# A change to a kernel

A Trainium2 kernel in raw Bass. Each change is traced through the code before it is run; then its result is given, and at the end why.

## The inputs

From the reference program:

~~~python
kernel_name = 'mk_gnn_resnorm_d4_gnn_r16_a645b5'
~~~

The reference program's inputs, by name, type and shape:

~~~text
x: float32 [3125, 64]
src: int32 [100000]
dst: int32 [100000]
edge_attr_4: float32 [100000, 4]
edge_type_9: int32 [100000]
node_vec: float32 [3125]
L0_gnn_Wq: float32 [64, 64]
L0_gnn_bq: float32 [64]
L0_gnn_Wk: float32 [64, 64]
L0_gnn_bk: float32 [64]
L0_gnn_Wv: float32 [64, 64]
L0_gnn_bv: float32 [64]
L0_gnn_Wo: float32 [64, 64]
L0_gnn_bo: float32 [64]
L0_gnn_Wf: float32 [64, 64]
L0_gnn_bf: float32 [64]
L0_gnn_gamma: float32 [64]
L0_gnn_beta: float32 [64]
L1_gnn_W: float32 [64, 64]
L1_gnn_We: float32 [3, 64]
L1_gnn_be: float32 [64]
L1_gnn_Wpre: float32 [192, 64]
L1_gnn_bpre: float32 [64]
L1_gnn_Wpost: float32 [832, 64]
L1_gnn_bpost: float32 [64]
L1_gnn_Wih: float32 [64, 192]
L1_gnn_bih: float32 [192]
L1_gnn_Whh: float32 [64, 192]
L1_gnn_bhh: float32 [192]
L2_gnn_W1a: float32 [64, 128]
L2_gnn_b1a: float32 [128]
L2_gnn_W1b: float32 [128, 128]
L2_gnn_b1b: float32 [128]
L2_gnn_W2a: float32 [128, 128]
L2_gnn_b2a: float32 [128]
L2_gnn_W2b: float32 [128, 128]
L2_gnn_b2b: float32 [128]
L2_gnn_Wlin: float32 [128, 64]
L2_gnn_blin: float32 [64]
L3_gnn_weights: float32 [3, 18, 64, 64]
L3_gnn_biases: float32 [3, 18, 64]
~~~

## The kernel

This version passes the check below. Parts that the changes do not touch are left out, as marked.

~~~python
from contextlib import ExitStack, nullcontext
import concourse.bass as bass
from concourse import mybir
F32 = mybir.dt.float32
BF16 = mybir.dt.bfloat16
I32 = mybir.dt.int32
I16 = mybir.dt.int16
U8 = mybir.dt.uint8
ALU = mybir.AluOpType
ACT = mybir.ActivationFunctionType
X_AXIS = mybir.AxisListType.X
P = 128
N, E, C, R = 3125, 100000, 64, 9
NB = 25
NP = NB * P
NV = N // NB
HEADS, HD = 4, 16
SLOTS = 16
# ... lines 19 to 36 left out
GROUPS = [list(range(g, min(g + 4, NB))) for g in range(0, NB, 4)]
BIASED = 7
PAIRS = [list(range(g, min(g + 2, NB))) for g in range(0, NB, 2)]
def build(nc, a, out):
# ... lines 41 to 57 left out
    with ExitStack() as ctx:
        sb = lambda name, shape, dt=F32: ctx.enter_context(nc.sbuf_tensor(name, shape, dt))
        sem = lambda name: ctx.enter_context(nc.semaphore(name))
        arena = sb("arena", [P, 26600])
        def at(off, parts, *shape, dt=F32):
            n = 1
            for s in shape:
                n *= s
            v = arena[0:parts, off:off + n]
            if dt != F32:
                v = v.bitcast(dt)
            if len(shape) == 2:
                v = v.rearrange("p (a b) -> p a b", b=shape[1])
            if len(shape) == 3:
                v = v.rearrange("p (a b c) -> p a b c", b=shape[1], c=shape[2])
            return v
# ... lines 74 to 89 left out
        G = [at(0, P, SLOTS, KV), at(GBUF, P, SLOTS, KV)]
# ... lines 91 to 107 left out
        hh = [at(4160 + 4240 * u, P, SLOTS, 2 * C) for u in range(2)]
# ... lines 109 to 112 left out
        sR = at(23700, P, NB, C)
        agg = at(7296, P, NB, 4, C)
        aggT = [at(4992 + 9 * P * h, P, 9 * P) for h in range(2)]
        gates = [at(14100 + 9 * 4 * C * c, P, 9, 4 * C) for c in range(3)]
        scrC = at(21100, P, 9, C)
# ... lines 118 to 129 left out
        T1 = sb("T1", [P, NP])
        T2 = sb("T2", [P, NP])
# ... lines 132 to 134 left out
        xN = sb("xN", [P, NB, C])
# ... lines 136 to 197 left out
        small = sb("small", [P, 24, NB])
# ... lines 199 to 211 left out
        totF = sb("totF", [P, 2])
        nv = sb("nv", [P, NB])
# ... lines 214 to 219 stand in the diff
        Wabm = sb("Wabm", [C + 1, 3 * C])
        Wedge = sb("Wedge", [C, C])
        WeT = sb("WeT", [C, 4])
        WeB = at(16250, C, 4, P)
# ... lines 224 to 231 stand in the diff
        W2b = sb("W2b", [P, 2 * C])
        bcol = sb("bcol", [P, 4])
# ... lines 234 to 237 left out
        tp = ctx.enter_context(nc.psum_tensor("tp", [P, 2, 512], F32))
        mm = ctx.enter_context(nc.psum_tensor("mm", [P, 2, 512], F32))
        l3 = ctx.enter_context(nc.psum_tensor("l3", [P, 3, 512], F32))
        hist = ctx.enter_context(nc.psum_tensor("hist", [P, 512], F32))
# ... lines 242 to 252 left out
        tp_full, tp_evac = sem("tp_full"), sem("tp_evac")
        mm_full, mm_evac = sem("mm_full"), sem("mm_evac")
        act_q, act_r = sem("act_q"), sem("act_r")
# ... lines 256 to 258 left out
        x_done, X1A, X1, X2, X3 = sem("x_done"), 1, 2, 3, 4
        sums_done, WV, AGG, OUT = sem("sums_done"), 1, 2, 5
# ... lines 261 to 282 left out
            sem(n) for n in ("pack_in", "pack_split", "pack_cast", "at_stored"))
        edges_counted, edges_known = sem("edges_counted"), sem("edges_known")
# ... lines 285 to 290 stand in the diff
        attrs_in = [sem(f"attrs_in{u}") for u in range(2)]
        h_ready, hmin_ready = sem("h_ready"), sem("hmin_ready")
# ... lines 293 to 311 left out
        def aligned(engine, begin, end):
            return nc.Fori(begin, end, engines=bass.OrderedEngineSet([engine.engine]),
# ... lines 314 to 333 stand in the diff
        chunk = [at(16250 + 1250 * u, P, EW, dt=I32) for u in range(2)]
        junk_sort = at(18750, P, EW)
# ... lines 336 to 341 left out
        WMAX = 128 * (NB - 1) + 64 + 32 + SLOTS
# ... lines 343 to 345 left out
        rel_banks = [l3[:, 0], l3[:, 1], l3[:, 2], hist[:], tp[:, 1]]
# ... lines 347 to 349 left out
        for p in range((NB + 1) // 2):
            for turn in range(3):
                for side in range(min(2, NB - 2 * p)):
                    n = 2 * turn + side
                    k = n % 3 if p < LATE else (6 * (p - LATE) + (n if 2 * p + 1 < NB else turn)) % 5
                    bank_of[p, turn, side], user_in_front[p, turn, side] = k, in_bank.get(k)
# ... lines 356 to 361 stand in the diff
        a_un3 = a_un[:, 0:6 * GW].rearrange("p (k h c) -> p h k c", h=2, c=GW)
        pack_sb = T1[:, NP // 2:NP // 2 + GW].bitcast(I32)
        even_sb = T1[:, NP // 2 + GW:NP // 2 + 2 * GW].bitcast(I32)
        odd_sb = T1[:, NP // 2 + 2 * GW:NP // 2 + 3 * GW].bitcast(I32)
        top_sb = at(12640, P, P, dt=I32)
        digits_of = lambda t: t.bitcast(U8).rearrange("p (c k) -> p k c", k=4)
        (K_, CNT_, START_, END_, DEG_, BIN_, BLKMAX_, RANK_, PER_, RB_, DEGR_, PTR_, REM_, MAXD_, NIT_, ZP_,
         SAFE_, HAS_, RATIO_, MU_, VAR_, STD_, LOGD_, CNTT_) = range(24)
        S = lambda k: small[:, k, :]
        SI = lambda k: smallI[:, k, :]
        def bc(ap2, n):
            return ap2.unsqueeze(2).to_broadcast([ap2.shape[0], ap2.shape[1], n])
# ... lines 374 to 376 left out
        def _(sp):
            dma = sp.dma_start
            row = lambda v: v.rearrange("(a n) -> a n", a=1)
# ... lines 380 to 386 left out
            sp.wait_ge(pads_clear, 1)
            dma(xN[0:NV], a["x"].rearrange("(p b) c -> p b c", b=NB)).then_inc(x_in, 16)
            dma(nv[0:NV], a["node_vec"].rearrange("(p b) -> p b", b=NB)).then_inc(x_in, 16)
            sp.wait_ge(unsorted_known, 1)
            flag = sp.value_load(unsorted[0:1, 0:1], min_val=0, max_val=1)
            with sp.If(flag > 0):
                with sp.Fori(0, EP // 2) as i:
                    for u in range(2):
                        sp.wait_ge(chunk_used, 2 * i + u + 1)
                        dma(chunk[u], dst_rows[bass.ds(2 * i + u, 1)].to_broadcast([P, EW])).then_inc(chunk_in[u], 16)
                sp.wait_ge(counts_done, 1)
                dma(ptr_tab.rearrange("(p b) -> p b", b=NB), S(START_)).then_inc(ptr_set, 16)
                sp.wait_ge(sort_out, 48 * EW)
                dma(dst_sb, sorted_dst.rearrange("(p n) a -> p (n a)", p=EP)).then_inc(resorted, 16)
                dma(rec_sb, sorted_rec.rearrange("(p n) c -> p n c", p=EP)).then_inc(resorted, 16)
            sp.wait_ge(dst_final, 1)
            dma(dst_tab.rearrange("(p n) -> p n", p=EP), dst_sb).then_inc(dst_out, 16)
            sp.wait_ge(tmin_cast, 1)
            dma(tmin_tab.rearrange("(p n) -> p n", p=EP), tmin_small).then_inc(tmin_out, 16)
            sp.wait_ge(tmin_out, 16)
# ... lines 407 to 423 left out
            sp.wait_ge(steps_out, 16)
            dma(stepW[:], row(step_tab)).then_inc(steps_in, 16)
            sp.wait_ge(info_out, 16 * NB)
# ... lines 427 to 429 left out
            for b in range(NB):
                sp.wait_ge(at_ready, b + 2)
# ... lines 432 to 439 left out
            for u in range(2):
                sp.wait_ge(lin_out[u], 16 * (pairs + 1))
# ... lines 442 to 445 left out
            for k, part in enumerate(B_PARTS):
                sp.wait_ge(ab_done, k + 1)
                dma(b_rows[:, part[0]:part[-1] + 1], sR[:, part[0]:part[-1] + 1]).then_inc(b_out, 16)
            sp.wait_ge(at_out, 16 * (NB + 1))
            def load_step(i, u):
                sp.wait_ge(index_used, 2 * i + u + 1)
                load_index(i + 1, u)
                sp.wait_ge(hmin_ready, 2 * i + u + 2)
                load_attrs(i + 1, u)
            with aligned(sp, 0, HI) as i:
                sp.wait_ge(pack_split, i + 1)
# ... lines 457 to 459 left out
            with sp.Fori(HI, pairs - 1) as i:
                for u in range(2):
                    load_step(i, u)
            sp.wait_ge(hist_done, 1)
            dma(cnt_tab.rearrange("(p b) c -> p b c", b=NB),
                histo[:].rearrange("p (b c) -> p b c", c=R)).then_inc(hist_out, 16)
            sp.wait_ge(at_stored, 16 * (NB + 1))
            sp.wait_ge(sums_done, AGG)
# ... lines 468 to 475 stand in the diff
        @block.gpsimd
        def _(pool):
# ... lines 478 to 493 left out
            pool.drain()
# ... lines 495 to 641 left out
        def _(pe):
            ring = {"tp": 0, "mm": 0}
            def transpose_group(aps):
# ... lines 645 to 647 left out
                for j, ap in enumerate(aps):
                    last = pe.transpose(tp[0:ap.shape[1], k % 2, j * P:(j + 1) * P], ap, ident[:])
# ... lines 650 to 655 left out
            def product_group(parts):
                k = ring["mm"]
                if k >= 2:
                    pe.wait_ge(mm_evac, k - 1)
                for rows, cols, terms in parts:
                    for t, (l, r) in enumerate(terms):
                        last = pe.matmul(mm[0:rows, k % 2, cols[0]:cols[1]], l, r,
                                         start=(t == 0), stop=(t == len(terms) - 1))
                last.then_inc(mm_full, 1)
                ring["mm"] = k + 1
            cols = lambda b: slice(b * P, (b + 1) * P)
# ... lines 667 to 710 left out
            def count_slots(hot):
                for j in range(4):
                    last = pe.matmul(l3[:, 0, :], identB[:], hot[:, j], start=False, stop=True, skip_group_check=True)
                return last
            def transpose_counts(done):
                pe.wait_ge(at_ready, done)
                pe.wait_ge(a_copied, done)
                for c in range(GW // P):
                    last = pe.transpose(tp[:, 0, c * P:(c + 1) * P], packed[:, c * P:(c + 1) * P], ident[:])
# ... lines 720 to 727 left out
            def count_types(n, g, u):
                pe.wait_ge(hist_oh, g + 2)
                for j in range(8):
                    last = pe.matmul(hist[:, 0:NB * R], oh_lo[:, u, :, j], oh_hi[n][u][:, :, j],
# ... lines 732 to 773 left out
            pe.wait_ge(mm_evac, ring["mm"])
            a_and_root = Wabm[:].rearrange("k (t c) -> k t c", c=C)[:, 0:3:2]
            for half, done, parts in zip(HALVES, (X1A, X1), (B_PARTS[0:2], B_PARTS[2:])):
                pe.wait_ge(x_done, done)
                for g in half:
                    transpose_group([x1R[:, b] for b in g])
                pe.wait_ge(tp_evac, ring["tp"])
# ... lines 781 to 786 left out
            def step1(i, u, with_hist):
# ... lines 788 to 792 left out
                for j in range(2):
                    last = pe.matmul(mm[:, j, :], eaT[u], Wslots[:, 8 * j:8 * j + 8].rearrange("p s c -> p (s c)"),
                                     start=True, stop=True)
                last.then_inc(edge_terms, 1)
                if with_hist:
                    count_types(1, 2 * i + u + 2 * HI, u)
            pe.wait_ge(mm_evac, ring["mm"])
# ... lines 800 to 807 left out
            pe.wait_ge(edges_counted, 1)
            pe.matmul(l3[:, 2, 0:1], ones[:], totF[:, 0:1], start=True, stop=True).then_inc(edges_known, 1)
# ... lines 810 to 820 stand in the diff
                                    [(aggT[h][:, cols(b - lo)], Wagg[:, h].rearrange("p a c -> p (a c)"))
                                     for h in range(2)])
                                   for j, b in enumerate(g)])
            def transpose_out(c):
# ... lines 825 to 854 stand in the diff
                pe.wait_ge(at_in[n % 5], 16 * (n // 5 + 1))
                if n >= 4:
                    pe.wait_ge(conv_evac, NB * c + b - depth + 1)
            def conv_terms(c, b, lo, hi):
                parts = parts3 if c else parts2
                w = parts.shape[2] * parts.shape[3]
                n = NB * c + b
                for t in range(lo, hi):
                    last = pe.matmul(conv_banks[c][b % len(conv_banks[c])][:, 0:w], atL[n % 5][:, cols(t)],
                                     parts[:, t].rearrange("p k c -> p (k c)"), start=(t == 0), stop=(t == NB - 1))
                if hi == NB:
                    last.then_inc(conv_full, 1)
# ... lines 867 to 872 left out
            def first_a(gi):
                pe.wait_ge(tp_evac, zT[gi])
                product_group([(P, (0, P * len(GROUPS[gi])), [(W1a[:], T1[0:C, span(GROUPS[gi])])])])
            def first_b(gi):
                pe.wait_ge(mm_evac, MM_MLP[0] + 2 * gi + 1)
                n = len(GROUPS[gi])
                product_group([(P, (0, P * n), [(W1b[:], ring2(0, gi, n))])])
            def first_h(gi):
                pe.wait_ge(mm_evac, MM_MLP[0] + 2 * gi + 2)
                transpose_group([hT[:, cols(b)] for b in GROUPS[gi]])
            def second_z(gi):
                pe.wait_ge(z_done, NG + gi + 1)
                pe.wait_ge(tp_evac, ring["tp"])
                for j, b in enumerate(GROUPS[gi]):
                    last = pe.transpose(tp[:, 0, j * P:(j + 1) * P], h1R[:, b], ident[:])
                last.then_inc(tp_full, 1)
                ring["tp"] += 1
                zT[gi] = ring["tp"]
            def second_a(gi):
                pe.wait_ge(tp_evac, zT[gi])
                n = len(GROUPS[gi])
                product_group([(P, (0, P * n), [(W2a[:], ring2(0, gi, n))])])
            def second_b(gi):
                pe.wait_ge(mm_evac, MM_MLP[1] + 3 * gi + 1)
# ... lines 897 to 903 left out
            def third_x(gi):
                pe.wait_ge(x_done, X2 + gi + 1)
                pe.wait_ge(tp_evac, ring["tp"])
                for j, b in enumerate(GROUPS[gi][::2]):
                    n = min(2, NB - b)
                    last = pe.transpose(tp[0:C * n, 0, j * P:(j + 1) * P],
                                        x1R[:, b:b + n].rearrange("p b c -> p (b c)"), ident[:])
                last.then_inc(tp_full, 1)
                ring["tp"] += 1
                hTs[gi] = ring["tp"]
            def bias_terms():
                w = 2 * R
                pe.wait_ge(counts_ready, 1)
                for q in range(4):
                    lo, hi = BIASED * q, min(BIASED * (q + 1), NB)
                    last = pe.transpose(l3[0:w * (hi - lo), 2, q * P:(q + 1) * P],
                                        cntR[:, lo:hi].rearrange("p b a r -> p (b a r)"), ident[:])
                last.then_inc(cntT_full, 1)
# ... lines 922 to 932 left out
            def relations(p, turn):
                if turn == 0 and p % 2 == 0:
                    pe.wait_ge(tp_evac, hTs[p // 2])
# ... lines 936 to 944 left out
                for side in range(min(2, NB - 2 * p)):
                    rows = slice(C * side, C * (side + 1))
                    pe.matmul(rel_banks[bank_of[p, turn, side]][:, 0:6 * C], T1[rows, cols(p)],
                              Wsixths[rows, SIXTH[turn] // 6].rearrange("k n r -> k (n r)"),
# ... lines 949 to 958 stand in the diff
                for b in range(NB):
                    if conv and b >= FIRST:
                        conv_begin(0, b)
                        conv_terms(0, b, 0, NB)
                    for gi, g in enumerate(GROUPS):
# ... lines 964 to 973 left out
                if conv:
                    conv_begin(1, 0)
                    pe.wait_ge(parts_ready, 4)
# ... lines 977 to 979 left out
                if conv:
                    pe.wait_ge(parts_ready, 5)
# ... lines 982 to 984 left out
                if conv:
                    pe.wait_ge(parts_ready, 6)
                head(8, 12)
                first_b(NG - 1)
                if conv:
                    pe.wait_ge(parts_ready, 7)
                head(12, 16)
                first_h(NG - 1)
                for gi in range(4, NG):
                    if conv:
                        pe.wait_ge(parts_ready, gi + 4)
                    head(GROUPS[gi][0], GROUPS[gi][-1] + 1)
                for s in range(NB):
                    tail = conv and s > 0
                    if tail:
                        if s == 1:
                            pe.wait_ge(tp_evac, TP_H1)
# ... lines 1002 to 1053 left out
        def _(act):
            row = lambda v: v.rearrange("(a n) -> a n", a=1)
            ring = {"tp": 0, "mm": 0, "q": 0}
            def copy_transposed(dst, n, width):
                k = ring["tp"]
                act.wait_ge(tp_full, k + 1)
                act.activation(dst, tp[0:width, k % 2, 0:n], ACT.Copy).then_inc(tp_evac, 1)
                ring["tp"] = k + 1
# ... lines 1062 to 1064 left out
            def asked():
                act.wait_ge(act_q, ring["q"] + 1)
                ring["q"] += 1
            n = 0
            def w(dst, src):
                nonlocal n
                act.dma_start(dst, src).then_inc(w_in, 16)
                n += 1
            row = lambda v: v.rearrange("(a n) -> a n", a=1)
# ... lines 1074 to 1078 left out
            w(W1[:], a["L1_gnn_W"])
# ... lines 1080 to 1082 left out
            w(Wabm[C:C + 1, 2 * C:], row(a["L1_gnn_bpost"]))
            w(Wedge[:], a["L1_gnn_Wpre"][2 * C:, :])
            for k in range(3):
                w(WeT[:, 1 + k:2 + k], a["L1_gnn_We"][k, :].rearrange("(n a) -> n a", a=1))
            w(WeT[:, 0:1], a["L1_gnn_be"].rearrange("(n a) -> n a", a=1))
# ... lines 1088 to 1096 stand in the diff
                w(bcol[:, j:j + 1], a["L2_gnn_" + k].rearrange("(n a) -> n a", a=1))
            for j, k in enumerate(("L0_gnn_gamma", "L0_gnn_beta", "L1_gnn_bpre", "L2_gnn_blin")):
                w(rowsB[:, j], row(a[k]).to_broadcast([P, C]))
            w(Wrel[0:C], a["L3_gnn_weights"][2].rearrange("r k n -> k r n"))
            assert n == NW
            copy_all(T1, C)
            copy_transposed(W1T, C, C)
            act.wait_ge(x_in, 32)
            act.activation(nv[:], nv[:], ACT.Ln, bias=ones[:, 0:1], accum_out=lsum[:, 0:1]).then_inc(edge_full, 1)
            k = 1 + len(PAIRS)
            act.wait_ge(mm_full, k + 1)
            act.activation(Wabm[0:C], mm[0:C, k % 2, 0:3 * C], ACT.Copy).then_inc(mm_evac, 1)
            def copy_counts(done):
                act.wait_ge(at_full, done)
                act.activation(packed, l3[:, 0, :], ACT.Copy).then_inc(a_copied, 1)
            def copy_tiles(done):
                act.wait_ge(at_out, 16 * done)
                act.wait_ge(at_full, done + 1)
                act.activation(atS, tp[:, 0, :], ACT.Copy).then_inc(at_ready, 1)
            act.wait_ge(steps_in, 16)
            act.drain().then_inc(at_ready, 1)
            act.drain().then_inc(at_out, 16)
            offset = act.alloc_register("window_offset")
            asked_for = act.alloc_register("windows_asked")
            def to_step(g):
                last = act.value_load(stepW[0:1, bass.ds(g - 1, 1)], min_val=0, max_val=WMAX)
# ... lines 1123 to 1138 left out
            with aligned(act, 0, pairs) as i:
                for u in range(2):
# ... lines 1141 to 1152 left out
                    for j in range(0, 4, 2):
# ... lines 1154 to 1156 left out
                        for k in range(2):
                            last = act.activation(onehotA[:, j + k], distance[k], ACT.Relu,
# ... lines 1159 to 1171 left out
            def std(lo=0, hi=NB):
                asked()
                act.activation(S(STD_)[:, lo:hi], S(VAR_)[:, lo:hi], ACT.Sqrt, bias=epsb[:], scale=1.0 / C).then_inc(
                    act_r, 1)
            MM_A = 2 + len(PAIRS) + len(GROUPS)
            def take_b(k):
                part = B_PARTS[k]
                bank = MM_A + k + (3 if k >= 2 else 0)
# ... lines 1180 to 1184 left out
            def take_a(gi):
                g = GROUPS[gi]
                bank = MM_A + gi + (2 if gi < 3 else 4)
                s = slice(g[0], g[-1] + 1)
                v = mm[:, bank % 2].rearrange("p (b c) -> p b c", c=2 * C)[:, 0:len(g)]
                act.wait_ge(mm_full, bank + 1)
                act.activation(aR[:, s], v[:, :, 0:C], ACT.Copy)
                act.activation(mpR[:, s], v[:, :, C:], ACT.Copy).then_inc(mm_evac, 1)
# ... lines 1193 to 1195 left out
            first, second = ((half[0][0], half[-1][-1] + 1) for half in HALVES)
# ... lines 1197 to 1212 left out
            def unpack(i):
# ... lines 1214 to 1219 left out
                act.drain().then_inc(pack_cast, 1)
                act.dma_start(at_tab[bass.ds(i, 1)].rearrange("a p n -> (a p) n"), a_un).then_inc(at_stored, 16)
            def step1(i, u, with_unpack):
                if True:
                    act.wait_ge(attrsT_full, 2 * i + u + 1)
                    act.activation(eaT[u], tp[0:3 * SLOTS, u, 0:P], ACT.Copy).then_inc(attrsT_ready, 1)
                    act.wait_ge(h_ready, 2 * i + u + 2)
                    act.activation(hh[u][:, :, C:2 * C], hh[u][:, :, 0:C], ACT.Square)
                    for dst, bias in ((hmax[u], neg[u]), (hmin[u], pos[u])):
                        for s in range(SLOTS):
                            last = act.activation(dst[:, s], hh[u][:, s, 0:C], ACT.Identity, bias=bias[:, s:s + 1])
                    last.then_inc(hmin_ready, 1)
                if with_unpack:
                    unpack(i)
            act.wait_ge(bias_clear, 1)
# ... lines 1235 to 1242 stand in the diff
            with act.Fori(HI, pairs) as i:
                for u in range(2):
                    step1(i, u, False)
            act.wait_ge(at_stored, 16 * (NB + 1))
            def chunk_std(c):
                lo, hi = CHUNKS[c][0][0], CHUNKS[c][-1][-1] + 1
                asked()
                act.activation(agg[:, lo:hi, 3], accS2[:, lo:hi], ACT.Sqrt, bias=epsb[:]).then_inc(act_r, 1)
            def copy_sums(c):
                lo = CHUNKS[c][0][0]
                for h in range(2):
                    for g in CHUNKS[c]:
# ... lines 1255 to 1271 stand in the diff
                act.activation(sR[:, s], sR[:, s], ACT.Tanh).then_inc(act_r, 1)
            chunk_std(0)
            copy_sums(0)
# ... lines 1275 to 1295 stand in the diff
                act.activation(dst, mm[:, k % 2, 0:n], ACT.Relu, bias=bcol[:, bias:bias + 1]).then_inc(mm_evac, 1)
            def first_z(gi):
                g = GROUPS[gi]
                copy_transposed(T1[0:C, g[0] * P:(g[-1] + 1) * P], P * len(g), C)
            def first_a(gi):
                n = len(GROUPS[gi])
                relu(gi, MM_MLP[0] + 2 * gi, ring2(0, gi, n), P * n, 0)
# ... lines 1303 to 1321 left out
            def copy_single(dst, n, width):
                act.wait_ge(tp_full, ring["tp"] + 1)
                act.activation(dst, tp[0:width, 0, 0:n], ACT.Copy).then_inc(tp_evac, 1)
                ring["tp"] += 1
            act.wait_ge(counts_ready, 1)
            def scale_terms(b):
# ... lines 1328 to 1331 left out
                for k in range(6):
                    r = SIXTH[0] + k
                    last = act.activation(prodL3[side].rearrange("p (c r) -> p c r", c=C)[:, :, r],
                                          rel_banks[bank_of[p, 0, side]][:, 0:6 * C].rearrange("p (c r) -> p c r", c=C)[:, :, k],
                                          ACT.Copy, scale=cntR[:, b].rearrange("p a r -> p (a r)")[:, r:r + 1])
                last.then_inc(l3_usedA, 1)
# ... lines 1338 to 1389 left out
        def _(dve):
            ring = {"mm": 0, "q": 0, "stage": 0}
            tt, ts, stt, red_ = dve.tensor_tensor, dve.tensor_scalar, dve.scalar_tensor_tensor, dve.tensor_reduce
            d = dve.drain
            def mm_take(fn):
                k = ring["mm"]
                dve.wait_ge(mm_full, k + 1)
                fn(mm[:, k % 2]).then_inc(mm_evac, 1)
                ring["mm"] = k + 1
            def ask(ins, meanwhile=None):
                ins.then_inc(act_q, 1)
                ring["q"] += 1
                if meanwhile:
                    meanwhile()
                dve.wait_ge(act_r, ring["q"])
            dve.memset(xN[96:P], 0.0)
# ... lines 1406 to 1411 stand in the diff
            dve.memset(epsb[:], EPS)
            dve.memset(accT[:], 0.0)
# ... lines 1414 to 1439 left out
            with dve.If(flag > 0):
# ... lines 1441 to 1446 left out
                with dve.Fori(0, EP // 2) as i:
                    for u in range(2):
                        dve.wait_ge(chunk_in[u], 16 * (i + 1))
                        for b in range(NB):
                            ts(junk_sort, chunk[u], nodeF[:, b:b + 1], None, op0=ALU.is_lt, op1=ALU.add,
                               accum_out=S(K_)[:, b:b + 1])
# ... lines 1453 to 1516 left out
            for n_pair, pair in enumerate(PAIRS):
# ... lines 1518 to 1525 left out
                bank = mm[:, k % 2].rearrange("p (b c) -> p b c", c=4 * C)[:, 0:n]
# ... lines 1527 to 1531 left out
            dve.tensor_copy(edgeB[:].rearrange("p a c -> p (a c)"), mm[:, ring["mm"] % 2, 0:4 * C])
            dve.tensor_copy(Wabm[C:C + 1, 0:C], mm[C:C + 1, ring["mm"] % 2, 0:C])
            dve.tensor_copy(Wslots[:], bm(mm[0:3 * SLOTS, ring["mm"] % 2, 5 * C:6 * C], SLOTS)).then_inc(w_spread, 1)
# ... lines 1535 to 1766 left out
            def type_hots(n, g, t, u):
                dve.wait_ge(hist_mm, g + 1)
                cols = bass.ds(t, 8)
                tt(oh_lo[:, u], lane_of[n], bm(partB[:, cols], P), ALU.is_equal)
                tt(oh_hi[n][u], code_of[n], bm(codeB[:, cols], NB * R), ALU.is_equal).then_inc(hist_oh, 1)
            def step0(i, u, with_hist):
# ... lines 1773 to 1794 left out
                for q in range(3):
                    dve.wait_ge(oh_summed, 6 * i + 3 * u + q + 1)
                    for j in range(4):
                        s = 4 * q + j
                        last = ts(onehot[:, (u + q) % 2, j], colI, G[u][:, s, 2 * C:2 * C + 1], digit[u][:, s:s + 1],
# ... lines 1800 to 1828 left out
            def layernorm(dst, src, lo=0, hi=NB, tmp=scr, meanwhile=None):
                dst, src, tmp = dst[:, lo:hi], src[:, lo:hi], tmp[:, 0:hi - lo]
                mu, var, std = (S(k)[:, lo:hi] for k in (MU_, VAR_, STD_))
                red_(mu, src, X_AXIS, ALU.add)
                d()
                ts(mu, mu, 1.0 / C, None, op0=ALU.mult)
                d()
                tt(dst, src, bc(mu, C), ALU.subtract)
                d()
                tt(tmp, dst, dst, ALU.mult)
                d()
                red_(var, tmp, X_AXIS, ALU.add)
                ask(d(), meanwhile)
                dve.reciprocal(std, std)
                d()
                tt(dst, dst, bc(std, C), ALU.mult)
                d()
# ... lines 1846 to 1869 left out
            for k, half in enumerate(HALVES):
# ... lines 1871 to 1879 left out
                d().then_inc(x_done, 1)
# ... lines 1881 to 1893 left out
            dve.tensor_copy(code_of[1], bc(codeI[0:ROW], 8))
            dve.wait_ge(mm_evac, ring["mm"])
            ask(d())
# ... lines 1897 to 1899 left out
            dve.memset(hh[1], 0.0)
            d().then_inc(hmin_ready, 1)
            d().then_inc(pack_split, 1)
# ... lines 1903 to 1908 stand in the diff
                         (hmin[u], accMn, ALU.min, red[:, 3 * C:4 * C]))
                dve.wait_ge(hmin_ready, g + 1)
                for t, acc, op, r in parts:
                    red_(r, t.rearrange("p s c -> p c s"), X_AXIS, op)
                d()
                for t, acc, op, r in parts:
# ... lines 1915 to 1917 left out
            def step1(i, u, with_hist):
# ... lines 1919 to 1933 left out
                tt(h, h, mm[:].rearrange("p a (s c) -> p (a s) c", c=C), ALU.add).then_inc(h_ready, 1)
# ... lines 1935 to 1944 left out
                end_step(u)
            with aligned(dve, 0, HI) as i:
# ... lines 1947 to 1953 stand in the diff
            d()
            add_step(2 * pairs, 1)
            dve.wait_ge(pack_cast, NB + 1)
            red_(totF[:, 0:1], edge_sums[:].rearrange("p k b -> p (k b)"), X_AXIS, ALU.add)
            d().then_inc(edges_counted, 1)
            dve.wait_ge(hist_mm, 4 * HI + 2)
            dve.tensor_copy(histo[:], hist[:, 0:NB * R]).then_inc(hist_done, 1)
            def range_of(c):
                lo, hi = CHUNKS[c][0][0], CHUNKS[c][-1][-1] + 1
                return slice(lo, hi), hi - lo
            def sums_of(c):
                s, n = range_of(c)
                tt(accS[:, s], accS[:, s], bc(S(SAFE_)[:, s], 2 * C), ALU.mult)
                d()
                tt(scrC[:, 0:n], accS1[:, s], accS1[:, s], ALU.mult)
                d()
                tt(accS2[:, s], accS2[:, s], scrC[:, 0:n], ALU.subtract)
                d()
                ts(accS2[:, s], accS2[:, s], 0.0, None, op0=ALU.max)
                d().then_inc(act_q, 1)
# ... lines 1974 to 1980 stand in the diff
                for k, g in enumerate(CHUNKS[c]):
                    bank = MM_AGG[c] + k
                    dve.wait_ge(mm_full, bank + 1)
                    w = slice(g[0], g[-1] + 1)
                    v = mm[:, bank % 2].rearrange("p (b c) -> p b c", c=2 * C)[:, 0:len(g)]
                    tt(mpR[:, w], mpR[:, w], v[:, :, 0:C], ALU.add)
                    tt(sR[:, w], v[:, :, C:2 * C], bc(S(RATIO_)[:, w], C), ALU.mult).then_inc(mm_evac, 1)
# ... lines 1988 to 2004 stand in the diff
                d()
                tt(gate(0), gate(0), sR[:, s], ALU.add)
# ... lines 2007 to 2013 stand in the diff
                tt(rest, src, parts[:, :, 0], ALU.subtract)
                d()
                dve.tensor_copy(parts[:, :, 1], rest)
                d()
                tt(rest, rest, parts[:, :, 1], ALU.subtract)
                d()
                dve.tensor_copy(parts[:, :, 2], rest)
                d().then_inc(parts_ready, 1)
            dve.wait_ge(edges_known, 1)
# ... lines 2023 to 2038 stand in the diff
                split(parts2[:, s], xN[:, s], scrC[:, 0:n])
# ... lines 2040 to 2044 left out
            def to_step(last, here):
                left, fresh = dve.snap(last) & 31, dve.snap(here) & 64
# ... lines 2047 to 2076 left out
            def conv_sum(c, b, acc, w):
                dve.wait_ge(conv_full, NB * c + b + 1)
                red_(acc[:, b], conv_banks[c][b % len(conv_banks[c])][:, 0:3 * w].rearrange("p (k c) -> p c k", k=3),
                     X_AXIS, ALU.add).then_inc(conv_evac, 1)
# ... lines 2081 to 2218 left out
~~~

## The check

Each version is built for the chip and then run in the instruction-level simulator with its race detector on. The run must end, and the outputs must be finite and agree with the reference within bounds. A version can fail by a data race, a semaphore race, a deadlock, NaN or inf, wrong values, a read of memory that it has not written, or a refusal by the build. The simulator fills memory that was never written with NaN and refuses most reads of bytes that still belong to an earlier tile.

## Change 1, to the kernel above

~~~diff
--- before.py
+++ after.py
@@ -214,6 +214,7 @@
         lsum = sb("lsum", [P, 2])
         ones = sb("ones", [P, P])
         epsb = sb("epsb", [P, 1])
+        unread = sb("unread", [P, 1])
         Wkvqf = sb("Wkvqf", [C + 1, 4 * C])
         Wo = sb("Wo", [C + 1, C])
         W1 = sb("W1", [C, C])
@@ -224,8 +225,11 @@
         edgeB = sb("edgeB", [P, 4, C])
         Wpost = sb("Wpost", [P, 3, 2, C])
         Wagg = sb("Wagg", [P, 2, 2, C])
-        Wih = sb("Wih", [C + 1, 3 * C])
-        Whh = sb("Whh", [C + 1, 3 * C])
+        Wgate = sb("Wgate", [P, 4 * C])
+        gate_bias = sb("gate_bias", [96, 4 * C], BF16)
+        onesB = sb("onesB", [96, P], BF16)
+        gate_rows = at(13300, 1, 2, 3 * C)
+        bias_row, bias_rest, bias_mid = at(13700, 1, 4 * C), at(13300, 1, 4 * C), at(13956, 1, 2 * C, dt=BF16)
         W1a = sb("W1a", [C, 2 * C])
         W1b = sb("W1b", [P, 2 * C])
         W2a = sb("W2a", [P, 2 * C])
@@ -285,6 +289,7 @@
         at_full, at_ready, at_out = sem("at_full"), sem("at_ready"), sem("at_out")
         at_in = [sem(f"at_in{k}") for k in range(5)]
         parts_ready, conv_full, conv_evac = sem("parts_ready"), sem("conv_full"), sem("conv_evac")
+        gate_full, gate_used, gate_rows_in = sem("gate_full"), sem("gate_used"), sem("gate_rows_in")
         attrsT_full, attrsT_ready, edge_terms = (sem(n) for n in ("attrsT_full", "attrsT_ready", "edge_terms"))
         lin_ready, lin_out = sem("lin_ready"), [sem(f"lin_out{u}") for u in range(2)]
         index_in, index_used = [sem(f"index_in{u}") for u in range(2)], sem("index_used")
@@ -314,20 +319,21 @@
                            head_slot={engine.engine: 0})
         block = ctx.enter_context(nc.Block())
         NCONST = 13
-        NW = 41
+        NW = 40
         TP_H1 = 8 * len(GROUPS) + 1
         HALVES = [GROUPS[0:3], GROUPS[3:]]
         W1T = T2[0:C, 1100:1100 + C]
         B_PARTS = [list(range(0, 8)), list(range(8, 12)), list(range(12, 20)), list(range(20, NB))]
         MM_AB = len(B_PARTS) + len(GROUPS)
-        MM_MLP = [2 + 2 * len(GROUPS) + 2 * len(PAIRS) + MM_AB, 2 + 4 * len(GROUPS) + 2 * len(PAIRS) + MM_AB]
+        MM_MLP = [2 + 2 * len(GROUPS) + len(PAIRS) + MM_AB, 2 + 4 * len(GROUPS) + len(PAIRS) + MM_AB]
         NG = len(GROUPS)
         LAG = 8
         CHUNKS = [GROUPS[0:2], GROUPS[2:4], GROUPS[4:]]
         CHUNK_PAIRS = [PAIRS[0:4], PAIRS[4:8], PAIRS[8:]]
-        MM_AGG = [MM_MLP[0] - 20 + k for k in (0, 2, 8)]
-        MM_GRU = [MM_MLP[0] - 20 + k for k in (4, 11, 15)]
-        FIRST = 3
+        MM_AGG = [MM_MLP[0] - 7 + k for k in (0, 2, 4)]
+        GATED = (0, 4, 8, len(PAIRS))
+        SPREAD = 5
+        FIRST = 4
         tmin_small = at(26575, EP, 5, dt=I16)
         dst_next = at(26585, EP, 1, dt=I32)
         descents = at(26586, EP, 2)
@@ -356,6 +362,7 @@
                     in_bank[k] = (p, turn, side)
         scaled_by_act = lambda p, side: 2 * p + side + 1
         scaled_by_dve = lambda p, turn, side: 4 * p + 2 * (turn - 1) + side + 1 if 2 * p + 1 < NB else 4 * p + turn
+        gate_banks = [l3[:, 0], l3[:, 1], l3[:, 2], hist[:]]
         conv_banks = [[l3[:, 0], l3[:, 1], l3[:, 2], hist[:]], [hist[:], tp[:, 1]]]
         distance = [T1[:, GW * k:GW * (k + 1)] for k in range(2)]
         a_un = T1[:, 0:NP // 2].bitcast(BF16)
@@ -468,8 +475,8 @@
             big = sp.value_load(totI[0:1, 2:3], min_val=0, max_val=1)
             with sp.If(big < 1):
                 for s in range(2 * NB):
-                    if s == FIRST:
-                        sp.wait_ge(x_done, X2)
+                    if s == 3:
+                        sp.wait_ge(sums_done, OUT + 2)
                     if s >= 5:
                         sp.wait_ge(conv_full, s - 4)
                     dma(atL[s % 5], at_tab[s % NB]).then_inc(at_in[s % 5], 16)
@@ -810,11 +817,12 @@
             def transpose_sums(c):
                 pe.wait_ge(sums_done, AGG + c)
                 for h in range(2):
+                    if h:
+                        pe.wait_ge(act_r, SPREAD + c + 1)
                     for g in CHUNKS[c]:
                         transpose_group([agg[:, b, 2 * h:2 * h + 2].rearrange("p a c -> p (a c)") for b in g])
-            def mix_sums(c):
-                pe.wait_ge(tp_evac, ring["tp"])
-                pe.wait_ge(mm_evac, ring["mm"])
+            def mix_sums(c, copied):
+                pe.wait_ge(tp_evac, copied)
                 lo = CHUNKS[c][0][0]
                 for g in CHUNKS[c]:
                     product_group([(P, (P * j, P * (j + 1)),
@@ -825,30 +833,34 @@
                 pe.wait_ge(sums_done, OUT + c)
                 for g in CHUNKS[c]:
                     transpose_group([sR[:, b] for b in g])
-            def gate_products(c):
-                pe.wait_ge(tp_evac, ring["tp"])
-                pe.wait_ge(mm_evac, ring["mm"])
-                for pair in CHUNK_PAIRS[c]:
-                    parts = []
-                    for j, b in enumerate(pair):
-                        o = 4 * C * j
-                        xb, ob = T2[0:C + 1, cols(b)], T1[0:C + 1, cols(b)]
-                        parts += [(P, (o, o + 2 * C), [(xb, Whh[:, 0:2 * C]), (ob, Wih[:, 0:2 * C])]),
-                                  (P, (o + 2 * C, o + 3 * C), [(ob, Wih[:, 2 * C:])]),
-                                  (P, (o + 3 * C, o + 4 * C), [(xb, Whh[:, 2 * C:])])]
-                    product_group(parts)
+            def gate_products(c, copied):
+                pe.wait_ge(tp_evac, copied)
+                for k in range(GATED[c], GATED[c + 1]):
+                    if k >= 4:
+                        pe.wait_ge(gate_used, k - 3)
+                    bank = gate_banks[k % 4]
+                    for j, b in enumerate(PAIRS[k]):
+                        pe.matmul(bank[:, 4 * C * j:4 * C * (j + 1)], onesB[:], gate_bias[:], start=True, stop=False)
+                        last = pe.matmul(bank[:, 4 * C * j:4 * C * (j + 1)], T2[:, cols(b)], Wgate[:],
+                                         start=False, stop=True)
+                    last.then_inc(gate_full, 1)
             transpose_sums(0)
-            mix_sums(0)
+            mix_sums(0, ring["tp"])
             transpose_sums(1)
-            mix_sums(1)
+            mix_sums(1, ring["tp"])
+            transpose_sums(2)
+            summed = ring["tp"]
             transpose_out(0)
-            gate_products(0)
-            transpose_sums(2)
-            mix_sums(2)
+            outs = [ring["tp"]]
+            mix_sums(2, summed)
             transpose_out(1)
-            gate_products(1)
+            outs.append(ring["tp"])
+            gate_products(0, outs[0])
             transpose_out(2)
-            gate_products(2)
+            outs.append(ring["tp"])
+            gate_products(1, outs[1])
+            gate_products(2, outs[2])
+            pe.wait_ge(gate_used, len(PAIRS))
             def conv_begin(c, b):
                 n = NB * c + b
                 depth = len(conv_banks[c])
@@ -949,10 +961,13 @@
                               start=True, stop=True).then_inc(l3_full, 1)
             def layers(conv):
                 if conv:
+                    pe.wait_ge(parts_ready, 1)
+                    for b in range(FIRST):
+                        conv_begin(0, b)
+                        conv_terms(0, b, 0, 8)
                     pe.wait_ge(parts_ready, 2)
                     for b in range(FIRST):
-                        conv_begin(0, b)
-                        conv_terms(0, b, 0, 16)
+                        conv_terms(0, b, 8, 16)
                     pe.wait_ge(parts_ready, 3)
                     for b in range(FIRST):
                         conv_terms(0, b, 16, NB)
@@ -1088,9 +1103,9 @@
             for j in range(3):
                 w(Wpost[:, j], a["L1_gnn_Wpost"][(1 + 4 * j) * C:(5 + 4 * j) * C, :].rearrange(
                     "(h p) n -> p h n", p=P))
-            for t, k in ((Wih, "ih"), (Whh, "hh")):
-                w(t[0:C], a["L1_gnn_W" + k])
-                w(t[C:C + 1], row(a["L1_gnn_b" + k]))
+            w(Wgate[0:C, 0:2 * C], a["L1_gnn_Whh"][:, 0:2 * C])
+            w(Wgate[0:C, 3 * C:], a["L1_gnn_Whh"][:, 2 * C:])
+            w(Wgate[C:, 0:3 * C], a["L1_gnn_Wih"])
             for t, k in ((W1a, "1a"), (W1b, "1b"), (W2a, "2a"), (W2b, "2b"), (Wlin, "lin")):
                 w(t[:], a["L2_gnn_W" + k])
             for j, k in enumerate(("b1a", "b1b", "b2a", "b2b")):
@@ -1235,8 +1250,11 @@
             act.dma_start(Wrel[C:], a["L3_gnn_weights"][2].rearrange("r k n -> k r n")).then_inc(rel_in, 16)
             for k in range(BIASED):
                 act.dma_start(rel_bias[2 * R * k:2 * R * (k + 1), k], a["L3_gnn_biases"][2]).then_inc(rel_in, 16)
+            for j, k in enumerate(("ih", "hh")):
+                act.dma_start(gate_rows[:, j], row(a["L1_gnn_b" + k])).then_inc(gate_rows_in, 16)
             asked()
             act.activation(S(LOGD_), S(LOGD_), ACT.Ln, bias=ones[:, 0:1]).then_inc(act_r, 1)
+            act.activation(unread[:], epsb[:], ACT.Sqrt)
             with aligned(act, 0, HI) as i:
                 for u in range(2):
                     step1(i, u, u == 0)
@@ -1255,17 +1273,22 @@
                         copy_transposed(aggT[h][:, (g[0] - lo) * P:(g[-1] + 1 - lo) * P], P * len(g), P)
             def copy_out(c):
                 for g in CHUNKS[c]:
-                    copy_transposed(T1[0:C, g[0] * P:(g[-1] + 1) * P], P * len(g), C)
+                    copy_transposed(T2[C:2 * C, g[0] * P:(g[-1] + 1) * P], P * len(g), C)
             def take_gates(c, first, last):
                 lo = CHUNKS[c][0][0]
-                for k in range(first, last):
-                    pair = CHUNK_PAIRS[c][k]
-                    bank = MM_GRU[c] + k
+                for k in range(GATED[c] + first, GATED[c] + last):
+                    pair = PAIRS[k]
                     b = slice(pair[0] - lo, pair[-1] + 1 - lo)
-                    v = mm[:, bank % 2].rearrange("p (b c) -> p b c", c=4 * C)[:, 0:len(pair)]
-                    act.wait_ge(mm_full, bank + 1)
+                    v = gate_banks[k % 4].rearrange("p (b c) -> p b c", c=4 * C)[:, 0:len(pair)]
+                    act.wait_ge(gate_full, k + 1)
                     act.activation(gates[c][:, b, 0:2 * C], v[:, :, 0:2 * C], ACT.Sigmoid)
-                    act.activation(gates[c][:, b, 2 * C:], v[:, :, 2 * C:], ACT.Copy).then_inc(mm_evac, 1)
+                    act.activation(gates[c][:, b, 2 * C:], v[:, :, 2 * C:], ACT.Copy).then_inc(gate_used, 1)
+            def square_sums(c):
+                asked()
+                for b in range(CHUNKS[c][0][0], CHUNKS[c][-1][-1] + 1):
+                    last = act.activation(gates[c][:, b - CHUNKS[c][0][0], 0:C], xN[:, b], ACT.Square,
+                                          accum_out=S(VAR_)[:, b:b + 1])
+                last.then_inc(act_r, 1)
             def chunk_tanh(c):
                 s = slice(CHUNKS[c][0][0], CHUNKS[c][-1][-1] + 1)
                 asked()
@@ -1275,21 +1298,23 @@
             chunk_std(1)
             copy_sums(1)
             chunk_std(2)
+            copy_sums(2)
             copy_out(0)
+            act.activation(unread[:], epsb[:], ACT.Sigmoid)
+            copy_out(1)
             act.wait_ge(sums_done, AGG + 2)
             take_gates(0, 0, 4)
+            copy_out(2)
+            take_gates(1, 0, 2)
             chunk_tanh(0)
-            copy_sums(2)
-            copy_out(1)
-            take_gates(1, 0, 2)
-            std(0, 8)
             take_gates(1, 2, 4)
-            copy_out(2)
+            take_gates(2, 0, 2)
             chunk_tanh(1)
-            take_gates(2, 0, 2)
-            std(8, 16)
             take_gates(2, 2, 5)
+            square_sums(0)
             chunk_tanh(2)
+            square_sums(1)
+            std(0, 16)
             std(16, 25)
             def relu(gi, k, dst, n, bias):
                 act.wait_ge(mm_full, k + 1)
@@ -1406,6 +1431,10 @@
             dve.memset(nv[96:P], 0.0)
             dve.memset(T1[C:C + 1], 1.0)
             dve.memset(Wabm[C:C + 1, 0:2 * C], 0.0)
+            dve.memset(Wgate[0:C, 2 * C:3 * C], 0.0)
+            dve.memset(Wgate[C:, 3 * C:], 0.0)
+            dve.memset(gate_bias[:], 0.0)
+            dve.memset(onesB[:], 1.0)
             dve.memset(zerosb[:], 0.0)
             dve.memset(codes[:], 1.0)
             dve.memset(totF[:, 1:2], float(E))
@@ -1903,6 +1932,21 @@
             d().then_inc(pack_cast, 1)
             d().then_inc(at_stored, 16)
             d().then_inc(h_ready, 1)
+            dve.wait_ge(gate_rows_in, 32)
+            tt(bias_row[:, 0:2 * C], gate_rows[:, 0, 0:2 * C], gate_rows[:, 1, 0:2 * C], ALU.add)
+            dve.tensor_copy(bias_row[:, 2 * C:].rearrange("p (t c) -> p t c", t=2), gate_rows[:, :, 2 * C:])
+            d()
+            dve.tensor_copy(gate_bias[0:1], bias_row)
+            d()
+            tt(bias_rest, bias_row, gate_bias[0:1], ALU.subtract)
+            d()
+            dve.tensor_copy(gate_bias[32:33], bias_rest)
+            dve.tensor_copy(bias_mid, bias_rest)
+            d()
+            tt(bias_rest, bias_rest, bias_mid, ALU.subtract)
+            d()
+            dve.tensor_copy(gate_bias[64:65], bias_rest)
+            d()
             def add_step(g, u):
                 blk = block_in(before)
                 parts = ((hh[u], accS, ALU.add, red[:, 0:2 * C]), (hmax[u], accMx, ALU.max, red[:, 2 * C:3 * C]),
@@ -1947,7 +1991,6 @@
                 for u in range(2):
                     step1(i, u, True)
             dve.wait_ge(at_stored, 16 * (NB + 1))
-            dve.memset(T1[C:C + 1], 1.0)
             with dve.Fori(HI, pairs) as i:
                 for u in range(2):
                     step1(i, u, False)
@@ -1974,7 +2017,6 @@
                 ring["q"] += 1
                 for dst, src in ((0, accS1), (1, accMn), (2, accMx)):
                     tt(agg[:, s, dst], src[:, s], rowH[:, s], ALU.add)
-                dve.wait_ge(act_r, ring["q"])
                 d().then_inc(sums_done, 1)
             def out_of(c):
                 s, n = range_of(c)
@@ -1988,17 +2030,23 @@
                 d()
                 tt(sR[:, s], sR[:, s], mpR[:, s], ALU.add)
                 d().then_inc(sums_done, 1)
+            def ask_for():
+                d().then_inc(act_q, 1)
+                ring["q"] += 1
+                return ring["q"]
             def candidate_of(c):
                 s, n = range_of(c)
                 gate = lambda k: gates[c][:, 0:n, k * C:(k + 1) * C]
-                dve.wait_ge(mm_evac, MM_GRU[c] + len(CHUNK_PAIRS[c]))
+                dve.wait_ge(gate_used, GATED[c + 1])
                 tt(sR[:, s], gate(0), gate(3), ALU.mult)
                 d()
                 tt(sR[:, s], sR[:, s], gate(2), ALU.add)
-                ask(d())
-            def state_of(c):
+                return ask_for()
+            def state_of(c, tanh):
                 s, n = range_of(c)
                 gate = lambda k: gates[c][:, 0:n, k * C:(k + 1) * C]
+                mu = S(MU_)[:, s]
+                dve.wait_ge(act_r, tanh)
                 tt(gate(0), x1R[:, s], sR[:, s], ALU.subtract)
                 d()
                 tt(gate(0), gate(0), gate(1), ALU.mult)
@@ -2007,7 +2055,18 @@
                 d()
                 tt(sR[:, s], gate(0), x1R[:, s], ALU.add)
                 d()
-                layernorm(xN, sR, s.start, s.stop, scrC)
+                red_(mu, sR[:, s], X_AXIS, ALU.add)
+                d()
+                ts(mu, mu, 1.0 / C, None, op0=ALU.mult)
+                d()
+                tt(xN[:, s], sR[:, s], bc(mu, C), ALU.subtract)
+            def scale_state(c):
+                s, n = range_of(c)
+                std = S(STD_)[:, s]
+                dve.reciprocal(std, std)
+                d()
+                tt(xN[:, s], xN[:, s], bc(std, C), ALU.mult)
+                d()
             def split(parts, src, rest):
                 dve.tensor_copy(parts[:, :, 0], src)
                 d()
@@ -2023,16 +2082,28 @@
             ts(totI[:, 2:3], l3[:, 2, 0:1], float(E), None, op0=ALU.is_lt)
             for c in range(3):
                 sums_of(c)
-            out_of(0)
-            out_of(1)
-            candidate_of(0)
-            out_of(2)
+            for c in range(3):
+                out_of(c)
             reset_loop()
             ring["mm"] = MM_MLP[0]
+            tanh = [candidate_of(0), candidate_of(1)]
+            state_of(0, tanh[0])
+            ask_for()
+            tanh.append(candidate_of(2))
+            state_of(1, tanh[1])
+            ask_for()
+            early_std = ask_for()
+            state_of(2, tanh[2])
+            d()
+            s, n = range_of(2)
+            tt(scrC, xN[:, s], xN[:, s], ALU.mult)
+            d()
+            red_(S(VAR_)[:, s], scrC, X_AXIS, ALU.add)
+            late_std = ask_for()
             for c in range(3):
-                if c:
-                    candidate_of(c)
-                state_of(c)
+                if c != 1:
+                    dve.wait_ge(act_r, late_std if c else early_std)
+                scale_state(c)
                 if c == 2:
                     d().then_inc(x_done, 1)
                 s, n = range_of(c)
~~~

### Trace

1. The hunks, in order.
 - Adds SBUF `unread`, `Wgate` [128,256], `gate_bias`/`onesB` (96 partitions, bf16), and arena views `gate_rows`, `bias_row`, `bias_rest`, `bias_mid`. Drops `Wih`, `Whh`.
 - Adds semaphores `gate_full`, `gate_used`, `gate_rows_in`.
 - Constants: `NW`, `MM_MLP`, `MM_AGG`, `GATED`, `SPREAD`, `FIRST`. `gate_banks` is three `l3` banks and `hist`.
 - SP: the wait at s==3 becomes `sums_done, OUT + 2`.
 - PE: `act_r` wait in `transpose_sums`, explicit `copied` marks, gate products in `gate_banks`, new order, conv start on 8 blocks.
 - ACT: weight loads, bias-row DMAs, dummy activations, `copy_out` into `T2[C:2C]`, `take_gates`, `square_sums`, new order.
 - DVE: memsets, bias split, one T1 memset gone, `act_r` wait gone in `sums_of`, `ask_for`, `state_of`, `scale_state`, new order.

2. Does `Wgate` reproduce the four gate columns? Rows 0:64 hold Whh r,z in columns 0:128, zero in 128:192, and Whh n in 192:256. Rows 64:128 hold Wih in 0:192 and zero in 192:256. With T2 rows 0:64 = x and 64:128 = out, columns 128:192 are the input n and 192:256 the hidden n, as `gate(2)` and `gate(3)` expect. Loads fall from 4 to 3, so `NW` 41 to 40 agrees.

3. Bias rows. `gate_rows` is 13300..13684, `bias_row` 13700..13956, `bias_rest` 13300..13556, and `bias_mid` 128 words at 13956, which gives 256 bf16. Both DMAs are covered by `wait_ge(gate_rows_in, 32)`. The residuals go to rows 0, 32 and 64 with a `d()` between dependent steps; all other rows are zero from the memset. `agg` ends at 7296+6400 = 13696, and DVE fills it later than these reads. Other occupants of 13300..14084 at that moment are in lines left out.

4. Can DVE block on `gate_rows_in`? ACT starts the DMAs before the `asked()` for LOGD, after the existing `bias_clear` wait, so no new cycle is visible.

5. PSUM. Per block j: bf16 matmul `start=True`, K=96, then fp32 matmul `start=False`, K=128, 256 columns. The second block's start clears the bank's bits, but block one's group has ended and the data stays. k=4 reuses bank 0 after `gate_used` 1; k=12 after 9. The earlier DVE read of `l3[:, 2, 0:1]` precedes the `sums_done` signals PE waits for; `hist` was copied before that. Conv starts after `gate_used` 13. Closed.

6. `mm` numbering: MM_MLP[0] = 2+14+13+11 = 40. Seven sum products make MM_AGG 33, 35, 37. MM_MLP[1] = 54 = 40+14. The old base was 53-20 = 33, so it agrees.

7. `tp` order. PE issues sums 0 (4 groups), 1 (4), 2 (6), then out 0, 1, 2 (2, 2, 3). ACT copies in that order. Is `aggT` overwritten while `mix_sums(0)` reads it? `transpose_sums(1)` follows that mix on PE, and the Trainium skill's tensor-engine page says matmuls complete in program order, so its `tp_full` covers the mix. The same holds for chunk 2.

8. `agg[..., 3]` is no longer waited for by DVE. PE waits `act_r >= 6, 7, 8` before h=1; h=0 reads only planes 0 and 1. Whether exactly five answers precede depends on lines left out.

9. Deadlock walk. `sums_done` 2,3,4 come without waiting for ACT. `out_of(0)`, `out_of(1)` need mixes 0 and 1, already issued. `transpose_out(0)` needs 5, then mix 2 is issued, which `out_of(2)` needs. ACT takes k=0..3 after `copy_out(1)`; PE issued those before `transpose_out(2)`. DVE asks tanh0 at `gate_used` 4, tanh1 at 8, square0, tanh2 at 13, square1, early std, late std. ACT answers tanh0, tanh1, square0, tanh2, square1, `std(0, 16)`, `std(16, 25)`. Before tanh1 it has taken k=0..9; before square0, all 13. No cycle.

10. `T2[C:2C]` replaces a ones row at C. Apart from the removed gate products, its users were the edge/root products, whose `mm_full` ACT has consumed before `copy_out`. Each `gate_products` waits for its own `copied` mark. T1's ones row has no remaining gate reader.

11. SP now fills `atL[3]` after `sums_done` 7 instead of X2. That covers `agg`, `aggT` and the mix products, but not the gates. The placement of `atL` is left out. Conv with FIRST=4 uses four banks and tiles 0..3. Block 4 waits `conv_evac` 1. `parts_ready` 1 covers blocks 0..7, matching `conv_terms(0, b, 0, 8)`. Closed apart from placement.

12. The new statistics path. `square_sums(1)` on ACT ends with
 `last = act.activation(..., ACT.Square, accum_out=S(VAR_)[:, b:b + 1])` for b=15, then `last.then_inc(act_r, 1)`.
 The next ACT work is `std(0, 16)`: `asked()`, then `act.activation(S(STD_)[:, lo:hi], S(VAR_)[:, lo:hi], ACT.Sqrt, ...)`. It reads VAR columns 0..15, including column 15 just written.
 What orders this? `asked()` waits for `act_q`. DVE sends that value by `early_std = ask_for()`, placed directly after the `ask_for()` for square1. `ask_for` only drains DVE and increments `act_q`; it has no `act_r` wait. The last `act_r` wait before it is `state_of(1, tanh[1])`, which predates square1 and even square0. So `act_q` may already hold the early-std value while ACT is still on the squares, and the wait passes at once.
 No `act.drain()` and no ACT wait on `act_r` stands between writer and reader.

13. Is same-engine order enough on ACT? The Trainium skill's vector-engine page warns of exactly this: a ScalarE accumulator output used as the next operation's `scale` operand was read stale with no semaphore between, and a same-engine read-after-write is treated as needing one. Here the value is the input tensor rather than the scale, but it is the same kind of unordered read after write. The queue being FIFO orders issue, not this visibility. The old code took the variance from DVE through `ask(d(), ...)`, a completed drain before ACT read it.

14. Remaining hand-offs. Chunk 2's VAR is reduced on DVE and drained by `late_std`. `gates[c]` as Square's junk output follows DVE's last reads, since `ask_for` drains. `scale_state(0)` waits `early_std` before rewriting xN, so the squares have been issued and `std(0, 16)` has completed. `scale_state(1)` is covered by the same value. `scrC` is [P,9,C] and chunk 2 has nine blocks. The two writes to `unread` are never read.

15. Forecast: the arithmetic, counts and handshake order hold as far as printed. The one visible unordered pair is ACT's accumulator write of VAR column 15 against ACT's Sqrt read of VAR[0:16]; the premature `act_q` cannot close it. The race detector is expected to report that first. The doubt is whether it treats this ACT pair as ordered; hidden arena placements and the count behind `SPREAD` rank below.

Verdict before the run: it fails with a data race (chance of passing: 38 in 100).

### Result

The version failed with a data race.

~~~text
RaceCondition: Single-core race (core 0)
READ(small) without proper synchronization with prior op WRITE(small) which is Activation instruction #3094, but this READ is only synchronized with Activation instructions through #3093.
Prior Instruction I-6778 : ACT Activation wait:S[act_q]>=11 out=[dt.float32@arena_set+14100:[[26600, 128], [1, 64]], dt.float32@small_set+500:[[600, 128], [1, 1]]] in=[dt.float32@xN_set:[[1600, 128], [1, 64]], 0, 1, 0] func=ActivationFunctionType.Square 
Current Instruction I-6798 : ACT Activation wait:S[act_q]>=14 out=[dt.float32@small_set+525:[[600, 128], [1, 16]]] in=[dt.float32@small_set+500:[[600, 128], [1, 16]], dt.float32@epsb_set:[[1, 128], [1, 1]], 0.015625, 0] func=ActivationFunctionType.Sqrt  update:S[act_r]++1
~~~

## Trying a fix

Step 12 found this fault. The message names column 0, not 15: `small`+500 is `VAR_` (20 * 25), written by `square_sums(0)` at `act_q` 11; the Sqrt waits 14. All sixteen sums need completion before `std(0, 16)`, so one drain after `square_sums(1)` suffices.

~~~diff
--- before.py
+++ after.py
@@ -1315,4 +1315,5 @@
             chunk_tanh(2)
             square_sums(1)
+            act.drain()
             std(0, 16)
             std(16, 25)
~~~

The drain completes both groups of squares before the Sqrt reads `VAR_`, whatever value `act_q` already holds. It changes no semaphore count and waits only for earlier ACT work, so it adds no deadlock and takes no space. What remains is a fault that the first one hid: the left-out placement of `atL`, later ACT writes over `gates`, or the numerical result of the new gate products. These weigh moderately. Chance of passing: 82 in 100.

The patched version passed the check.

The pass confirms that ACT order was all the check lacked: the drain cures the fault for the simulator, while the patched version was not run on a chip. It keeps the squares on ACT and the requests without a wait. It gives up only overlap between the last Squares and the Sqrt. The same drain inside `square_sums`, before its increment, would likely serve too.

## Why change 1 failed

The deciding rule comes from the message: program order on ACT does not order a read after a write. In the older kernel DVE reduced the variance and sent it through `ask(d(), meanwhile)`, a completed drain before the request.

Chip harm is unclear. The Trainium skill's vector-engine page reports a stale ScalarE accumulator output when the next operation uses it as `scale`; here it is an input tensor. Not run on a chip.

The trace in hindsight. The forecast was right. Step 12 decided it: `early_std` can arrive before the squares finish, and no drain stands between writer and reader. Step 13 added the accumulator warning.

Step 15 is false in "The one visible unordered pair is ACT's accumulator write of VAR column 15". Columns 0 to 15 are all undrained.

The message's `act_q` values settle step 8's doubt. It shows 11 for square0 and 14 for early std; the code puts tanh2 and square1 between them. Counting back past tanh0 and tanh1 puts the three chunk deviations at 6, 7 and 8, matching `SPREAD = 5`. The pass of the patched version settles, for the simulator, the arena placements left open in steps 3 and 11, which rested on left-out lines. Step 15's doubt about ACT pairs is settled too.

To carry over. When a reduction moves onto ACT as `accum_out` and a later ACT instruction reads it, look between them for an ACT drain, or for a wait on a count that is reached only after the accumulator writes complete. A request semaphore that DVE raises without waiting for those writes does not order the read after them.
